# A change to a kernel

A Trainium2 kernel in raw Bass. Each change is traced through the code before it is run; then its result is given, and at the end why.

## The inputs

The reference program's inputs, by name, type and shape:

~~~text
x: float32 [8, 384, 32, 32]
L0_conv_ln_w: float32 [384]
L0_conv_ln_b: float32 [384]
L0_conv_in_proj_w: float32 [1536, 384]
L0_conv_conv_w: float32 [768, 3]
L0_conv_conv_b: float32 [768]
L0_conv_x_proj_w: float32 [56, 768]
L0_conv_dt_proj_w: float32 [768, 24]
L0_conv_dt_proj_b: float32 [768]
L0_conv_A_log: float32 [768, 16]
L0_conv_D: float32 [768]
L0_conv_out_proj_w: float32 [384, 768]
L0_conv_mlp_w1: float32 [1536, 384]
L0_conv_mlp_b1: float32 [1536]
L0_conv_mlp_w2: float32 [384, 1536]
L0_conv_mlp_b2: float32 [384]
L1_conv_gate_w: float32 [384, 4]
L1_conv_gate_b: float32 [4]
L1_conv_w1: float32 [4, 384, 384]
L1_conv_b1: float32 [4, 384]
L1_conv_w2: float32 [4, 384, 384]
L1_conv_b2: float32 [4, 384]
~~~

## The kernel

This version passes the check below. Parts that the changes do not touch are left out, as marked.

~~~python
from contextlib import ExitStack
import numpy as np
import concourse.bass as bass
from concourse import mybir
F32 = mybir.dt.float32
ALU = mybir.AluOpType
ACT = mybir.ActivationFunctionType
AX = mybir.AxisListType
P = 128
NB, C, L = 8, 384, 1024
T = 512
HALVES = L // T
NU = NB * HALVES
DI, NS, RANK = 768, 16, 24
NX = RANK + 2 * NS
HID = 4 * C
E, KTOP = 4, 2
KC, KD, KH = C // P, DI // P, HID // P
CH = T // P
G3 = 3
NG = KD // G3
# ... lines 22 to 27 stand in the diff
        self.b, self.half, self.n = b, half, b * HALVES + half
        self.static = isinstance(b, int)
    def ds(self):
        return bass.ds(self.b, 1)
class Event:
    def __init__(self, sem, per_unit, step=1, primed=False):
        self.sem, self.per_unit, self.step = sem, per_unit, step
# ... lines 35 to 37 left out
    def inc_by(self, instruction):
        instruction.then_inc(self.sem, self.step)
    def wait(self, eng, unit, i=None, back=0):
        i = self.per_unit - 1 if i is None else i
        if unit.static and unit.n < back:
            return
        eng.wait_ge(self.sem, unit.n * (self.per_unit * self.step)
                    + (self.base + (i + 1 - back * self.per_unit) * self.step))
def build(nc, a, out):
    with ExitStack() as ctx:
        def sem(name):
            return ctx.enter_context(nc.semaphore(name))
        x_d = a["x"].rearrange("b (k p) l -> b p k l", p=P)
        out_d = out.rearrange("b (k p) l -> b p k l", p=P)
        x1_t = nc.dram_tensor("x1_scratch", (NB, C, L), F32).ap()
        x1_d = x1_t.rearrange("b (k p) l -> b p k l", p=P)
        b_d = nc.dram_tensor("b_rows", (2, NS, T), F32).ap()
# ... lines 55 to 57 left out
        ident = keep("ident", [P, P])
        st1 = keep("st1", [P, NB, HALVES, KC, 6])
        gn0 = keep("gn0", [P, KC, NB, 2])
        eps = keep("eps", [P, 1])
        psum = [ctx.enter_context(nc.psum_tensor(f"bank{i}", [P, BANK], F32)) for i in range(8)]
# ... lines 63 to 66 left out
        self.sem, self.n, self.at = sem, 0, {}
    def add(self, instruction, mark=None):
# ... lines 69 to 78 left out
        for src, dst, mark in ((mv[:, :, :, 0], mean_ps, "mean"), (tmp, var_ps, "var")):
# ... lines 80 to 99 left out
def layer0(nc, outer, a, sem, psum, ident, st1, gn0, eps, x_d, x1_d, b_d):
    with ExitStack() as ctx:
        def sb(name, shape):
            return ctx.enter_context(nc.sbuf_tensor(name, shape, F32))
        w_in = sb("w_in", [P, KC, 2 * DI])
        w_xp = sb("w_xp", [P, KD, NX])
        w_dt = sb("w_dt", [P, DI])
        w_out = sb("w_out", [P, KD, C])
        conv_w = sb("conv_w", [P, KD, 3])
        conv_b = sb("conv_b", [P, KD])
        dt_b = sb("dt_b", [P, KD])
# ... lines 111 to 114 left out
        b_in = sb("b_in", [P, 2 * KD])
        b1 = sb("b1", [P, KH])
        b2 = sb("b2", [P, KC])
        mean_w = sb("mean_w", [P, P])
        wring = sb("wring", [P, 3, 768])
# ... lines 120 to 135 stand in the diff
        vv = sb("vv", [P, 2, G3, T])
        hh = sb("hh", [P, 2, G3, T])
        hl = sb("hl", [P, NS, KD])
        yy = sb("yy", [P, CH, DI])
        group = vv[:, :, :, :].rearrange("p a g t -> p (a g t)")[:, 0:KC * C].rearrange(
            "p (k c) -> p k c", k=KC)
        st0 = da[:, 0, 0, 0:KC * NB * HALVES * 6].rearrange(
# ... lines 143 to 149 stand in the diff
        s_small, s_group, s_big = sem("small"), sem("group"), sem("big")
        s_xs = [sem(f"stat_x{i}") for i in range(4)]
        s_in = sem("w_in_loaded")
        dv = Chain(sem("b1_dve"))
        s_bact, s_bpe = sem("b1_act"), sem("b1_pe")
        with nc.Block() as block:
            @block.vector
            def _(eng):
# ... lines 158 to 219 left out
        def ev(name, per_unit, step=1, primed=False):
            return Event(sem(name), per_unit, step, primed)
        e_bb = [ev(f"b_row{i}", NS // 4, 16) for i in range(4)]
        e_da, e_v, e_scan = ev("dA", SLOTS), ev("v", SLOTS), ev("scanned", SLOTS)
        e_ht, e_mac, e_hl = ev("hT", SLOTS * CH), ev("mac", SLOTS * CH), ev("h_last", SLOTS)
        e_yt, e_yz = ev("yT", KD), ev("y_skip", KD)
        e_zp, e_sz, e_gt = ev("z_proj", KD), ev("silu_z", KD), ev("gated", KD)
# ... lines 227 to 233 stand in the diff
        e_gn, e_mu, e_ce = ev("gn_applied", KC), ev("ln_mean", 1), ev("centred", KC)
        e_sq, e_var, e_rs = ev("squares", KC), ev("ln_var", 1), ev("ln_rstd", 2)
        e_xh = ev("xhat", KC)
        e_xm, e_xe, e_hi = ev("xm_proj", KD), ev("xm_copied", KD), ev("halo_in", 2)
        e_cv, e_hs, e_xc = ev("conv", 3 * KD), ev("halo_saved", 2), ev("xc", KD)
        e_xp, e_db, e_bw = ev("x_proj", 1), ev("dbc", 1), ev("b_stored", 1, 16)
# ... lines 240 to 279 stand in the diff
            n = k // NG
            if n == 0:
                e_bw.wait(eng, u)
            if n >= 4:
                e_v.wait(eng, u, NG * (n - 4) + NG - 1)
            else:
                e_v.wait(eng, u, NG * (n + NS - 4) + NG - 1, back=1)
            e_bb[n % 4].inc_by(eng.dma_start(
                bb[:, n % 4, :], b_d[u.half, n:n + 1, :].to_broadcast([P, T])))
        def scan_pool(eng, u, k):
            n, g = k // NG, k % NG
            if n == 0:
                e_w.wait(eng, u, G3 * g + G3 - 1)
            if g == 0:
                e_bb[n % 4].wait(eng, u, n // 4)
            if k >= 2:
                e_scan.wait(eng, u, k - 2)
# ... lines 297 to 303 stand in the diff
            if n == 0:
                e_dt.wait(eng, u, G3 * g + G3 - 1)
            if k >= 2:
                e_scan.wait(eng, u, k - 2)
            else:
# ... lines 309 to 315 stand in the diff
            n, g = k // NG, k % NG
            e_da.wait(eng, u, k)
            e_v.wait(eng, u, k)
            if k >= 2:
                e_ht.wait(eng, u, CH * (k - 2) + CH - 1)
                e_hl.wait(eng, u, k - 2)
            else:
                e_ht.wait(eng, u, CH * (SLOTS - 2 + k) + CH - 1, back=1)
                e_hl.wait(eng, u, SLOTS - 2 + k, back=1)
            for i in range(G3):
                j = G3 * g + i
                start = hl[:, n, j:j + 1] if u.half else 0.0
                ins = eng.tensor_tensor_scan(hh[:, k % 2, i, :], da[:, k % 2, i, :],
# ... lines 329 to 351 left out
        def scan_pe(eng, u, k):
            e_scan.wait(eng, u, k)
            for c in range(CH):
                if k >= 1:
                    e_mac.wait(eng, u, CH * (k - 1) + c)
                else:
                    e_mac.wait(eng, u, CH * (SLOTS - 1) + c, back=1)
                for i in range(G3):
                    ins = eng.transpose(ht[c][:, i * P:(i + 1) * P],
# ... lines 361 to 407 stand in the diff
                        e_zp.wait(eng, u, q)
                        e_sz.inc_by(eng.activation(hr[:, q % 3, :], bank("Z", q)[:, :], ACT.Silu,
                                                   bias=b_in[:, KD + q:KD + q + 1]))
                def dve(eng):
                    for q in range(j - 2, j + 1):
                        e_sz.wait(eng, u, q)
# ... lines 414 to 716 stand in the diff
                            for q in range(0, 2 * NG, NG):
                                scan_sync(eng, scan, q)
                        if k + 2 * NG < SLOTS and k % NG == 0:
                            scan_sync(eng, scan, k + 2 * NG)
                    if name == "pool":
                        scan_pool(eng, scan, k)
                    if name == "act":
                        scan_act(eng, scan, k)
                    if name == "dve":
# ... lines 726 to 742 stand in the diff
            with eng.Fori(0, NB - 1) as i:
                step(eng, name, scan=Unit(i, 1), posts=Unit(i, 0), pres=Unit(i + 1, 0))
                step(eng, name, scan=Unit(i + 1, 0), posts=Unit(i, 1), pres=Unit(i + 1, 1))
            step(eng, name, scan=Unit(NB - 1, 1), posts=Unit(NB - 1, 0))
            step(eng, name, posts=Unit(NB - 1, 1))
        with nc.Block() as block:
            @block.sync
            def _(eng):
# ... lines 751 to 753 left out
                e_st.wait(eng, Unit(NB - 1, 1))
# ... lines 755 to 766 left out
def layer1(nc, outer, a, sem, psum, ident, st1, eps, x1_d, w_d, out_d):
    with ExitStack() as ctx:
        def sb(name, shape):
            return ctx.enter_context(nc.sbuf_tensor(name, shape, F32))
        w1 = sb("w1e", [P, E, KC, C])
        w2 = sb("w2e", [P, E, KC, C])
        b1 = sb("b1e", [P, E, KC])
# ... lines 774 to 801 left out
        pres = sb("pres", [P, KTOP, E])
# ... lines 803 to 976 left out
        def ev(name, per_unit, step=1):
            return Event(sem(name), per_unit, step)
# ... lines 979 to 988 left out
        def wait_image(event, eng, b, back=0):
# ... lines 990 to 1131 left out
    w_m1 = l0("mlp_w1").reshape(KH // 2, 2, P, KC, P).transpose(0, 4, 1, 3, 2)
    w_m2 = l0("mlp_w2").reshape(KC, P, 2, KH // 2, P).transpose(0, 2, 4, 3, 1)
# ... lines 1134 to 1168 left out
~~~

## The check

Each version is built for the chip and then run in the instruction-level simulator with its race detector on. The run must end, and the outputs must be finite and agree with the reference within bounds. A version can fail by a data race, a semaphore race, a deadlock, NaN or inf, wrong values, a read of memory that it has not written, or a refusal by the build. The simulator fills memory that was never written with NaN and refuses most reads of bytes that still belong to an earlier tile. The race detector takes semaphore waits and drains, with what follows from them, as order. Queue order serves between TensorE's matmuls and transposes, except in the row-tile case below; on another engine it does not order a compute instruction's write after an earlier compute instruction's read, whatever the distance. It also counts as data races, when nothing orders them, two engines on one PSUM bank and 32-partition quadrant, reads included; two matmuls from different row tiles of one tiling mode into one bank and quadrant; and two Pool instructions in which different Q7 cores both read or both write the same 16 partitions, the cores being counted from each operand's start partition. A wait on an engine's compute instruction covers its earlier compute instructions. Most reads of SBUF or PSUM bytes last written under another tensor's name are refused, padding included.

## Change 1, to the kernel above

~~~diff
--- before.py
+++ after.py
@@ -22,6 +22,8 @@
 SLOTS = NS * NG
 GN_EPS, LN_EPS = 1e-5, 1e-5
 GN_CH = C // 32
+HH = KH // 2
+DENSE_SLOTS = SLOTS - 1
 BANK = 512
 class Unit:
     def __init__(self, b, half):
@@ -120,16 +122,14 @@
         xn = sb("xn", [P, 2, KC, T])
         xc = sb("xc", [P, 2, KD, T])
         hr = sb("hr", [P, 3, T])
-        tt = sb("tt", [P, KC, T])
         xr = sb("xr", [P, KC, T])
         xm = sb("xm", [P, 3, T + 2])
+        tt = xm[:, :, 0:T]
         halo = sb("halo", [P, KD, 2])
         rstd = sb("rstd", [P, T])
         dbc = sb("dbc", [P, T])
-        spa = sb("spa", [P, 2, T])
-        spb = sb("spb", [P, 2, T])
-        dt = sb("dt", [P, KD, T])
-        wu = sb("wu", [P, KD, T])
+        dt = sb("dt", [P, 2, KD, T])
+        wu = sb("wu", [P, 2, KD, T])
         ct = sb("ct", [P, 2, CH, NS])
         bb = sb("bb", [P, 4, T])
         da = sb("da", [P, 2, G3, T])
@@ -143,7 +143,7 @@
             "p (k b h s) -> p k b h s", k=KC, b=NB, h=HALVES)
         mv0 = da[:, 1, 0, 0:KC * NB * 2].rearrange("p (k b s) -> p k b s", k=KC, b=NB)
         tmp0 = da[:, 1, 1, 0:KC * NB].rearrange("p (k b) -> p k b", k=KC)
-        xs = [xn[:, 0, :, :], xn[:, 1, :, :], tt[:, :, :], xr[:, :, :]]
+        xs = [xn[:, 0, :, :], xn[:, 1, :, :], hr[:, :, :], xr[:, :, :]]
         small = [(conv_w, "conv_w"), (conv_b, "conv_b"), (dt_b, "dt_b"), (d_sk, "D"),
                  (a_neg, "A_log"), (ln_w, "ln_w"), (ln_b, "ln_b"), (b1, "mlp_b1"),
                  (b2, "mlp_b2")]
@@ -227,7 +227,7 @@
         e_op, e_t = ev("out_proj", KC), ev("t_copied", KC)
         e_m1, e_ge, e_m2 = (
             ev("mlp1", KH, primed=True), ev("gelu", KH), ev("mlp2", 2 * KC, primed=True))
-        e_x1, e_bn = ev("x1", KC), ev("x1_stats", KC, primed=True)
+        e_x1, e_bn = ev("x1", 2 * KC), ev("x1_stats", KC, primed=True)
         e_xr, e_st = ev("xr_loaded", 1, 16), ev("x1_stored", 1, 16, primed=True)
         e_ws = [ev(f"mlp_w{i}", 4, 16) for i in range(3)]
         e_xin = ev("x_loaded", 1, 16)
@@ -240,40 +240,41 @@
         e_ct, e_cc = ev("C_T", 1), ev("C_copied", 1)
         e_dp, e_sp = ev("dt_proj", KD), ev("softplus", 4 * KD)
         e_dt, e_w = ev("dt", KD), ev("dt_x", KD)
-        post_list = ([("Y", j, (e_yz, j)) for j in range(KD)]
-                     + [("Z", j, (e_sz, j)) for j in range(KD)]
-                     + [("O", m, (e_t, m)) for m in range(KC)]
-                     + [("M1", m, (e_ge, m)) for m in range(KH)]
-                     + [("M2", m, (e_x1, m)) for m in range(KC)])
-        pre_list = ([("MU", 0, (e_ce, KC - 1)), ("VAR", 0, (e_rs, 0))]
-                    + [("XM", j, (e_xe, j)) for j in range(KD)]
-                    + [("XP", 0, (e_db, 0)), ("CT", 0, (e_cc, 0))]
-                    + [("DT", j, (e_sp, 4 * j + 1)) for j in range(KD)])
-        post_pos = {(s[0], s[1]): i for i, s in enumerate(post_list)}
-        pre_pos = {(s[0], s[1]): i for i, s in enumerate(pre_list)}
+        order = ([("post", "Y", j, (e_yz, j)) for j in range(KD)]
+                 + [("post", "Z", j, (e_sz, j)) for j in range(KD)]
+                 + [("post", "O", m, (e_t, m)) for m in range(KC)]
+                 + [("post", "M1", m, (e_ge, m)) for m in (0, 1)]
+                 + [("pre", "MU", 0, (e_ce, KC - 1))]
+                 + [("post", "M1", m, (e_ge, m)) for m in (2, 3)]
+                 + [("pre", "VAR", 0, (e_rs, 0))]
+                 + [("post", "M1", m, (e_ge, m)) for m in (4, 5)]
+                 + [("post", "M2", m, (e_x1, m)) for m in range(KC)]
+                 + [("post", "M1", m, (e_ge, m)) for m in range(HH, KH)]
+                 + [("post", "M2", m, (e_x1, m)) for m in range(KC, 2 * KC)]
+                 + [("pre", "XM", j, (e_xe, j)) for j in range(KD)]
+                 + [("pre", "XP", 0, (e_db, 0)), ("pre", "CT", 0, (e_cc, 0))]
+                 + [("pre", "DT", j, (e_sp, 4 * j + 1)) for j in range(KD)])
         NDB = 4
-        dense = psum[4:8]
-        ht = psum[0:4]
+        place = {(s[1], s[2]): i for i, s in enumerate(order)}
+        dense, ht = psum[4:8], psum[0:4]
         def bank(name, i):
-            pos = post_pos.get((name, i), pre_pos.get((name, i)))
-            return dense[pos % NDB]
-        def bank_free(eng, unit, name, i):
-            if (name, i) in post_pos:
-                pos, own, other, back = post_pos[(name, i)], post_list, pre_list, -1
-                if unit.static and unit.n >= NU - 1:
-                    other, back = post_list, 1
+            return dense[place[(name, i)] % NDB]
+        def bank_free(eng, units, name, i):
+            pos = place[(name, i)]
+            same = [s for q, s in enumerate(order[:pos]) if q % NDB == pos % NDB and s[0] in units]
+            if same:
+                kind, _, _, (event, at) = same[-1]
+                event.wait(eng, units[kind], at)
+                return
+            if "pre" in units:
+                kind, unit, back = "pre", units["pre"], 1
+            elif units["post"].n + 1 < NU:
+                kind, unit, back = "pre", units["post"], -1
             else:
-                pos, own, other, back = pre_pos[(name, i)], pre_list, post_list, 2
-                if unit.static and unit.n < 2:
-                    other, back = pre_list, 1
-            if pos >= NDB:
-                event, at = own[pos - NDB][2]
-                event.wait(eng, unit, at)
-                return
-            before = [s for q, s in enumerate(other) if q % NDB == pos % NDB]
-            event, at = before[-1][2]
+                kind, unit, back = "post", units["post"], 1
+            same = [s for q, s in enumerate(order) if q % NDB == pos % NDB and s[0] == kind]
+            event, at = same[-1][3]
             event.wait(eng, unit, at, back=back)
-        scan_w = {}
         def scan_sync(eng, u, k):
             if k % NG:
                 return
@@ -297,7 +298,7 @@
             else:
                 e_scan.wait(eng, u, SLOTS - 2 + k, back=1)
             e_v.inc_by(eng.tensor_tensor(
-                vv[:, k % 2, :, :], wu[:, G3 * g:G3 * g + G3, :],
+                vv[:, k % 2, :, :], wu[:, u.half, G3 * g:G3 * g + G3, :],
                 bb[:, n % 4:n % 4 + 1, :].to_broadcast([P, G3, T]), ALU.mult))
         def scan_act(eng, u, k):
             n, g = k // NG, k % NG
@@ -309,7 +310,7 @@
                 e_scan.wait(eng, u, SLOTS - 2 + k, back=1)
             for i in range(G3):
                 j = G3 * g + i
-                ins = eng.activation(da[:, k % 2, i, :], dt[:, j, :], ACT.Exp,
+                ins = eng.activation(da[:, k % 2, i, :], dt[:, u.half, j, :], ACT.Exp,
                                      scale=a_neg[:, j, n:n + 1])
             e_da.inc_by(ins)
         def scan_dve(eng, u, k):
@@ -361,47 +362,51 @@
                                         hh[:, k % 2, i, c * P:(c + 1) * P], ident[:, :])
                 e_ht.inc_by(ins)
         def hid(u, m):
-            if m < KD:
-                return xc[:, u.half, m, :]
-            if m < KD + KC:
-                return xn[:, u.half, m - KD, :]
-            return hr[:, m - KD - KC, :]
+            return hr[:, m - HH, :] if HH <= m < HH + 3 else xc[:, u.half, m % 9, :]
         def stream(q):
-            return a["w_m1"][q] if q < KH // 2 else a["w_m2"][q - KH // 2]
+            h, r = q // 6, q % 6
+            return a["w_m1"][3 * h + r] if r < 3 else a["w_m2"][2 * (r - 3) + h]
         def stream_sync(eng, u, q):
+            h, r = (q - 3) // 6, (q - 3) % 6
             if q < 3:
-                e_m2.wait(eng, u, 2 * KC - 3 + q, back=1)
-            elif q < KH // 2 + 3:
-                e_m1.wait(eng, u, 2 * (q - 3) + 1)
+                e_m2.wait(eng, u, KC + q, back=1)
+            elif r < 3:
+                e_m1.wait(eng, u, HH * h + 2 * r + 1)
             else:
-                e_m2.wait(eng, u, q - 3 - KH // 2)
+                e_m2.wait(eng, u, KC * h + r - 3)
             e_ws[q % 3].inc_by(eng.dma_start(wring[:, q % 3, :], stream(q)))
-        def post(u):
-            st = []
+        def stages_of(units):
+            st = {}
+            u, v = units.get("post"), units.get("pre")
             def y_stage(j):
                 def pe(eng):
                     if j == 0:
                         e_mac.wait(eng, u)
-                    bank_free(eng, u, "Y", j)
+                    bank_free(eng, units, "Y", j)
                     for c in range(CH):
                         ins = eng.transpose(bank("Y", j)[:, c * P:(c + 1) * P],
                                             yy[:, c, j * P:(j + 1) * P], ident[:, :])
                     e_yt.inc_by(ins)
+                    yield 0.5
                 def dve(eng):
                     e_yt.wait(eng, u, j)
                     e_yz.inc_by(eng.scalar_tensor_tensor(
                         out=xc[:, u.half, j, :], in0=xc[:, u.half, j, :],
                         scalar=d_sk[:, j:j + 1], in1=bank("Y", j)[:, :],
                         op0=ALU.mult, op1=ALU.add))
-                return (0.5, {"pe": pe, "dve": dve})
+                st[("Y", j)] = (0.5, {"pe": (0, pe), "dve": (1, dve)})
             def z_stage(j):
                 def pe(eng):
-                    bank_free(eng, u, "Z", j)
+                    bank_free(eng, units, "Z", j)
                     for k in range(KC):
                         ins = eng.matmul(bank("Z", j)[:, :], w_in[:, k, DI + j * P:DI + (j + 1) * P],
                                          xn[:, u.half, k, :], start=(k == 0), stop=(k == KC - 1))
-                    e_zp.inc_by(ins)
+                        if k == KC - 1:
+                            e_zp.inc_by(ins)
+                        yield 1
                 def act(eng):
+                    if j == 2:
+                        last_pre(eng)
                     for q in range(j - 2, j + 1):
                         if q >= 3:
                             e_gt.wait(eng, u, q - 3)
@@ -414,303 +419,338 @@
                         e_yz.wait(eng, u, q)
                         e_gt.inc_by(eng.tensor_tensor(xc[:, u.half, q, :], xc[:, u.half, q, :],
                                                       hr[:, q % 3, :], ALU.mult))
-                return (3, {"pe": pe} | ({"act": act, "dve": dve} if j % 3 == 2 else {}))
+                st[("Z", j)] = (3, {"pe": (0, pe)}
+                                | ({"act": (1, act), "dve": (1, dve)} if j % 3 == 2 else {}))
+            def last_pre(eng):
+                if not (u.static and u.n >= NU - 1):
+                    e_dt.wait(eng, u, back=-1)
             def o_stage(m):
                 def pe(eng):
-                    bank_free(eng, u, "O", m)
+                    bank_free(eng, units, "O", m)
                     e_gt.wait(eng, u)
                     for k in range(KD):
                         ins = eng.matmul(bank("O", m)[:, :], w_out[:, k, m * P:(m + 1) * P],
                                          xc[:, u.half, k, :], start=(k == 0), stop=(k == KD - 1))
-                    e_op.inc_by(ins)
+                        if k == KD - 1:
+                            e_op.inc_by(ins)
+                        yield 1
                 def act(eng):
                     if m == 0:
                         e_m1.wait(eng, u, back=1)
                     e_op.wait(eng, u, m)
                     e_t.inc_by(eng.activation(tt[:, m, :], bank("O", m)[:, :], ACT.Copy))
-                return (6, {"pe": pe, "act": act})
+                st[("O", m)] = (6, {"pe": (0, pe), "act": (1, act)})
             def m1_stage(m):
+                q = m // 2 + (3 if m >= HH else 0)
                 def pe(eng):
-                    bank_free(eng, u, "M1", m)
+                    bank_free(eng, units, "M1", m)
                     if m == 0:
                         e_t.wait(eng, u)
                     if m % 2 == 0:
-                        e_ws[m // 2 % 3].wait(eng, u, m // 2 // 3)
-                    w = wring[:, m // 2 % 3, :].rearrange("p (m k c) -> p m k c", m=2, k=KC)
+                        e_ws[q % 3].wait(eng, u, q // 3)
+                    w = wring[:, q % 3, :].rearrange("p (m k c) -> p m k c", m=2, k=KC)
                     for k in range(KC):
                         ins = eng.matmul(bank("M1", m)[:, :], w[:, m % 2, k, :], tt[:, k, :],
                                          start=(k == 0), stop=(k == KC - 1))
-                    e_m1.inc_by(ins)
+                        if k == KC - 1:
+                            e_m1.inc_by(ins)
+                        yield 1
                 def act(eng):
-                    for q in range(m - 3, m + 1):
-                        e_m1.wait(eng, u, q)
-                        e_ge.inc_by(eng.activation(hid(u, q), bank("M1", q)[:, :], ACT.Gelu,
-                                                   bias=b1[:, q:q + 1]))
-                return (3, {"pe": pe} | ({"act": act} if m % 4 == 3 else {}))
-            def m2_stage(m):
+                    if m == HH + 2 and v:
+                        e_var.wait(eng, v)
+                    if m == KH - 1:
+                        e_m2.wait(eng, u, KC - 1)
+                    for i in range(m - 2, m + 1):
+                        e_m1.wait(eng, u, i)
+                        e_ge.inc_by(eng.activation(hid(u, i), bank("M1", i)[:, :], ACT.Gelu,
+                                                   bias=b1[:, i:i + 1]))
+                st[("M1", m)] = (3, {"pe": (0, pe)} | ({"act": (1, act)} if m % 3 == 2 else {}))
+            def m2_stage(i):
+                h, m = i // KC, i % KC
+                q = 3 + 6 * h + m
                 def pe(eng):
-                    bank_free(eng, u, "M2", m)
-                    for h in range(2):
-                        q = KH // 2 + 2 * m + h
-                        e_ws[q % 3].wait(eng, u, q // 3)
+                    bank_free(eng, units, "M2", i)
+                    e_ws[q % 3].wait(eng, u, q // 3)
+                    w = wring[:, q % 3, :].rearrange("p (k c) -> p k c", k=HH)
+                    for k in range(HH):
                         if m == 0:
-                            e_ge.wait(eng, u, 6 * h + 5)
-                        w = wring[:, q % 3, :].rearrange("p (k c) -> p k c", k=6)
-                        for k in range(6):
-                            ins = eng.matmul(bank("M2", m)[:, :], w[:, k, :], hid(u, 6 * h + k),
-                                             start=(h + k == 0), stop=(h == 1 and k == 5))
-                        e_m2.inc_by(ins)
+                            e_ge.wait(eng, u, HH * h + k)
+                        ins = eng.matmul(bank("M2", i)[:, :], w[:, k, :], hid(u, HH * h + k),
+                                         start=(k == 0), stop=(k == HH - 1))
+                        if k == HH - 1:
+                            e_m2.inc_by(ins)
+                        yield 1
                 def dve(eng):
-                    if m == 0:
+                    if i == 0:
                         e_xr.wait(eng, u)
-                    e_m2.wait(eng, u, 2 * m + 1)
-                    e_x1.inc_by(eng.scalar_tensor_tensor(
-                        out=xr[:, m, :], in0=bank("M2", m)[:, :], scalar=b2[:, m:m + 1],
-                        in1=xr[:, m, :], op0=ALU.add, op1=ALU.add))
+                    e_m2.wait(eng, u, i)
+                    if h == 0:
+                        e_x1.inc_by(eng.scalar_tensor_tensor(
+                            out=xr[:, m, :], in0=bank("M2", i)[:, :], scalar=b2[:, m:m + 1],
+                            in1=xr[:, m, :], op0=ALU.add, op1=ALU.add))
+                        return
                     e_x1.wait(eng, u, m)
+                    e_x1.inc_by(eng.tensor_tensor(xr[:, m, :], xr[:, m, :], bank("M2", i)[:, :],
+                                                  ALU.add))
+                    e_x1.wait(eng, u, i)
                     e_bn.inc_by(eng.bn_stats(
                         st1[:, u.ds(), u.half, m, :].rearrange("p o s -> p (o s)"), xr[:, m, :]))
-                return (12, {"pe": pe, "dve": dve})
-            def dma_stage(q):
+                st[("M2", i)] = (HH, {"pe": (0, pe), "dve": (1, dve)})
+            def load_x():
                 def sync(eng):
-                    stream_sync(eng, u, q)
-                return (0, {"sync": sync})
-            def load_xr():
+                    e_zp.wait(eng, v, back=2)
+                    e_xin.inc_by(eng.dma_start(xn[:, v.half, :, :], x_half(x_d, v)))
+                def dve(eng):
+                    e_xin.wait(eng, v)
+                    for k in range(KC):
+                        s = [gn0[:, k, v.ds(), i] for i in range(2)]
+                        e_gn.inc_by(eng.tensor_scalar(
+                            xn[:, v.half, k, :], xn[:, v.half, k, :], s[0], s[1],
+                            ALU.subtract, ALU.mult))
+                return sync, dve
+            def mu_stage():
+                def pe(eng):
+                    bank_free(eng, units, "MU", 0)
+                    e_gn.wait(eng, v)
+                    for k in range(KC):
+                        ins = eng.matmul(bank("MU", 0)[:, :], mean_w[:, :], xn[:, v.half, k, :],
+                                         start=(k == 0), stop=(k == KC - 1))
+                    e_mu.inc_by(ins)
+                    yield 3
+                def dve(eng):
+                    e_mu.wait(eng, v)
+                    for k in range(KC):
+                        e_ce.inc_by(eng.tensor_tensor(xn[:, v.half, k, :], xn[:, v.half, k, :],
+                                                      bank("MU", 0)[:, :], ALU.subtract))
+                def act(eng):
+                    e_gt.wait(eng, v, back=2)
+                    for k in range(KC):
+                        e_ce.wait(eng, v, k)
+                        e_sq.inc_by(eng.activation(hr[:, k, :], xn[:, v.half, k, :], ACT.Square))
+                st[("MU", 0)] = (3, {"pe": (0, pe), "dve": (1, dve), "act": (1, act)})
+            def var_stage():
+                def pe(eng):
+                    bank_free(eng, units, "VAR", 0)
+                    for k in range(KC):
+                        e_sq.wait(eng, v, k)
+                        ins = eng.matmul(bank("VAR", 0)[:, :], mean_w[:, :], hr[:, k, :],
+                                         start=(k == 0), stop=(k == KC - 1))
+                    e_var.inc_by(ins)
+                    yield 3
+                def act(eng):
+                    e_xh.wait(eng, v, back=1)
+                    e_var.wait(eng, v)
+                    e_rs.inc_by(eng.activation(rstd[:, :], bank("VAR", 0)[:, :], ACT.Ln,
+                                               bias=eps[:, 0:1]))
+                    e_rs.wait(eng, v, 0)
+                    e_rs.inc_by(eng.activation(rstd[:, :], rstd[:, :], ACT.Exp, scale=-0.5))
+                def dve(eng):
+                    e_rs.wait(eng, v)
+                    for k in range(KC):
+                        e_xh.inc_by(eng.tensor_tensor(xn[:, v.half, k, :], xn[:, v.half, k, :],
+                                                      rstd[:, :], ALU.mult))
+                st[("VAR", 0)] = (3, {"pe": (0, pe), "act": (1, act), "dve": (2, dve)})
+            def xm_stage(j):
+                q = j // 3
+                def pe(eng):
+                    bank_free(eng, units, "XM", j)
+                    e_xh.wait(eng, v)
+                    for k in range(KC):
+                        ins = eng.matmul(bank("XM", j)[:, :], w_in[:, k, j * P:(j + 1) * P],
+                                         xn[:, v.half, k, :], start=(k == 0), stop=(k == KC - 1))
+                        if k == KC - 1:
+                            e_xm.inc_by(ins)
+                        yield 1
+                def act(eng):
+                    if q:
+                        e_hs.wait(eng, v, 0)
+                        e_cv.wait(eng, v, 8)
+                    elif j == 0:
+                        e_hs.wait(eng, v, back=1)
+                        e_cv.wait(eng, v, back=1)
+                        e_dt.wait(eng, v, back=1)
+                        e_m1.wait(eng, v, back=2)
+                    e_xm.wait(eng, v, j)
+                    e_xe.inc_by(eng.activation(xm[:, j % 3, 2:T + 2], bank("XM", j)[:, :],
+                                               ACT.Identity, bias=b_in[:, j:j + 1]))
+                def dve(eng):
+                    edge = xm[:, :, 0:2]
+                    if q:
+                        e_cv.wait(eng, v, 8)
+                    else:
+                        e_cv.wait(eng, v, back=1)
+                        e_m1.wait(eng, v, back=2)
+                    if v.half:
+                        e_hs.wait(eng, v, q, back=1)
+                        ins = eng.tensor_copy(edge, halo[:, 3 * q:3 * q + 3, :])
+                    else:
+                        ins = eng.memset(edge, 0.0)
+                    e_hi.inc_by(ins)
+                    e_xe.wait(eng, v, j)
+                    e_hi.wait(eng, v, q)
+                    e_hs.inc_by(eng.tensor_copy(halo[:, 3 * q:3 * q + 3, :], xm[:, :, T:T + 2]))
+                    if q:
+                        e_xc.wait(eng, v, 2)
+                    else:
+                        e_m2.wait(eng, v, back=2)
+                    for tap in range(3):
+                        for i in range(3 * q, 3 * q + 3):
+                            src = xm[:, i % 3, 2 - tap:T + 2 - tap]
+                            w = conv_w[:, i, 2 - tap:3 - tap]
+                            if tap == 0:
+                                ins = eng.tensor_scalar(hr[:, i % 3, :], src, w, None, ALU.mult)
+                            else:
+                                e_cv.wait(eng, v, 9 * q + 3 * (tap - 1) + i % 3)
+                                ins = eng.scalar_tensor_tensor(
+                                    out=hr[:, i % 3, :], in0=src, scalar=w, in1=hr[:, i % 3, :],
+                                    op0=ALU.mult, op1=ALU.add)
+                            e_cv.inc_by(ins)
+                def silu(eng):
+                    if q == 0:
+                        e_m2.wait(eng, v, back=2)
+                    for i in range(3 * q, 3 * q + 3):
+                        e_cv.wait(eng, v, 9 * q + 6 + i % 3)
+                        e_xc.inc_by(eng.activation(xc[:, v.half, i, :], hr[:, i % 3, :], ACT.Silu,
+                                                   bias=conv_b[:, i:i + 1]))
+                st[("XM", j)] = (3, {"pe": (0, pe), "act": (1, act)}
+                                 | ({"dve": (1, dve), "act2": (2, silu)} if j % 3 == 2 else {}))
+            def xp_stage():
+                def pe(eng):
+                    bank_free(eng, units, "XP", 0)
+                    for k in range(KD):
+                        e_xc.wait(eng, v, k)
+                        ins = eng.matmul(bank("XP", 0)[0:NX, :], w_xp[:, k, :],
+                                         xc[:, v.half, k, :], start=(k == 0), stop=(k == KD - 1))
+                        if k == KD - 1:
+                            e_xp.inc_by(ins)
+                        yield 1
+                def act(eng):
+                    e_bw.wait(eng, v, back=1)
+                    e_dp.wait(eng, v, back=1)
+                    e_ct.wait(eng, v, back=1)
+                    e_xp.wait(eng, v)
+                    e_db.inc_by(eng.activation(dbc[0:NX, :], bank("XP", 0)[0:NX, :], ACT.Copy))
                 def sync(eng):
-                    e_st.wait(eng, u, back=1)
-                    e_bn.wait(eng, u, back=1)
-                    e_xr.inc_by(eng.dma_start(xr[:, :, :], x_half(x_d, u)))
-                return (0, {"sync": sync})
-            def store_x1():
-                def sync(eng):
-                    e_x1.wait(eng, u)
-                    e_st.inc_by(eng.dma_start(x_half(x1_d, u), xr[:, :, :]))
-                return (0, {"sync": sync})
-            st.append(load_xr())
-            st += [y_stage(j) for j in range(KD)]
-            st += [dma_stage(q) for q in range(3)]
-            st += [z_stage(j) for j in range(KD)]
-            st += [o_stage(m) for m in range(KC)]
-            for m in range(KH):
-                st.append(m1_stage(m))
-                if m % 2:
-                    st.append(dma_stage(m // 2 + 3))
-            for m in range(KC):
-                st.append(m2_stage(m))
-                if m == 0:
-                    st += [dma_stage(9), dma_stage(10)]
-                if m == 1:
-                    st += [dma_stage(11)]
-            st.append(store_x1())
-            return st
+                    e_db.wait(eng, v)
+                    e_bw.inc_by(eng.dma_start(b_d[v.half, :, :], dbc[RANK:RANK + NS, :]))
+                st[("XP", 0)] = (6, {"pe": (0, pe), "act": (0, act), "sync": (1, sync)})
+            def ct_stage():
+                def pe(eng):
+                    e_db.wait(eng, v)
+                    bank_free(eng, units, "CT", 0)
+                    for c in range(CH):
+                        ins = eng.transpose(bank("CT", 0)[:, c * P:(c + 1) * P],
+                                            dbc[:, c * P:(c + 1) * P], ident[:, :])
+                    e_ct.inc_by(ins)
+                    yield 0.5
+                def dve(eng):
+                    e_ct.wait(eng, v)
+                    c_t = bank("CT", 0)[:, :].rearrange("p (c r) -> p c r", c=CH)
+                    e_cc.inc_by(eng.tensor_copy(ct[:, v.half, :, :], c_t[:, :, RANK + NS:NX]))
+                st[("CT", 0)] = (0.5, {"pe": (0, pe), "dve": (1, dve)})
+            def dt_stage(j):
+                def pe(eng):
+                    bank_free(eng, units, "DT", j)
+                    e_dp.inc_by(eng.matmul(bank("DT", j)[:, :], w_dt[:, j * P:(j + 1) * P],
+                                           dbc[:, :], start=True, stop=True))
+                    yield 1
+                sa, sb_ = tt[:, j % 3, :], hr[:, j % 3, :]
+                def act(eng):
+                    if j >= 3:
+                        e_dt.wait(eng, v, j - 3)
+                    e_dp.wait(eng, v, j)
+                    ps = bank("DT", j)[:, :]
+                    e_sp.inc_by(eng.activation(sb_, ps, ACT.Abs, bias=dt_b[:, j:j + 1]))
+                    e_sp.inc_by(eng.activation(sa, ps, ACT.Identity, bias=dt_b[:, j:j + 1]))
+                    e_sp.wait(eng, v, 4 * j)
+                    e_sp.inc_by(eng.activation(sb_, sb_, ACT.Exp, scale=-1.0))
+                    e_sp.wait(eng, v, 4 * j + 2)
+                    e_sp.inc_by(eng.activation(sb_, sb_, ACT.Ln, bias=1.0))
+                def dve(eng):
+                    if j == 0:
+                        e_da.wait(eng, v, back=2)
+                        e_v.wait(eng, v, back=2)
+                    e_sp.wait(eng, v, 4 * j + 3)
+                    e_dt.inc_by(eng.scalar_tensor_tensor(
+                        out=dt[:, v.half, j, :], in0=sa, scalar=0.0, in1=sb_,
+                        op0=ALU.max, op1=ALU.add))
+                    e_dt.wait(eng, v, j)
+                    e_w.inc_by(eng.tensor_tensor(wu[:, v.half, j, :], dt[:, v.half, j, :],
+                                                 xc[:, v.half, j, :], ALU.mult))
+                st[("DT", j)] = (1, {"pe": (0, pe), "act": (0, act), "dve": (1, dve)})
+            def load_xr(eng):
+                e_st.wait(eng, u, back=1)
+                e_bn.wait(eng, u, back=1)
+                e_xr.inc_by(eng.dma_start(xr[:, :, :], x_half(x_d, u)))
+            def store_x1(eng):
+                e_x1.wait(eng, u)
+                e_st.inc_by(eng.dma_start(x_half(x1_d, u), xr[:, :, :]))
+            loads = {}
+            if u:
+                for j in range(KD):
+                    y_stage(j)
+                    z_stage(j)
+                for m in range(KC):
+                    o_stage(m)
+                for m in range(KH):
+                    m1_stage(m)
+                for i in range(2 * KC):
+                    m2_stage(i)
+                loads[("Y", 0)] = [load_xr] + [lambda eng, q=q: stream_sync(eng, u, q)
+                                               for q in range(3)]
+                for q in range(3, 12):
+                    h, r = (q - 3) // 6, (q - 3) % 6
+                    at = ("M1", HH * h + 2 * r + 1) if r < 3 else ("M2", KC * h + r - 3)
+                    loads[at] = [lambda eng, q=q: stream_sync(eng, u, q)]
+                loads[("M2", 2 * KC - 1)] = [store_x1]
+            if v:
+                sync, gn = load_x()
+                mu_stage()
+                var_stage()
+                for j in range(KD):
+                    xm_stage(j)
+                xp_stage()
+                ct_stage()
+                for j in range(KD):
+                    dt_stage(j)
+                before = ("O", 0) if u else ("MU", 0)
+                loads.setdefault(before, []).append(sync)
+                st[before][1]["dve0"] = (0 if u else -1, gn)
+            return st, loads
         def x_half(d, u):
             s = slice(u.half * T, (u.half + 1) * T)
             if u.static:
                 return d[u.b, :, :, s]
             return d[u.ds(), :, :, s].rearrange("o p k l -> (o p) k l")
-        def pre_front(u):
-            st = []
-            def load():
-                def sync(eng):
-                    e_m2.wait(eng, u, back=2)
-                    e_xin.inc_by(eng.dma_start(xn[:, u.half, :, :], x_half(x_d, u)))
-                def dve(eng):
-                    e_xin.wait(eng, u)
-                    for k in range(KC):
-                        s = [gn0[:, k, u.ds(), i] for i in range(2)]
-                        e_gn.inc_by(eng.tensor_scalar(
-                            xn[:, u.half, k, :], xn[:, u.half, k, :], s[0], s[1],
-                            ALU.subtract, ALU.mult))
-                return (0, {"sync": sync, "dve": dve})
-            def mu_stage():
-                def pe(eng):
-                    bank_free(eng, u, "MU", 0)
-                    e_gn.wait(eng, u)
-                    for k in range(KC):
-                        ins = eng.matmul(bank("MU", 0)[:, :], mean_w[:, :], xn[:, u.half, k, :],
-                                         start=(k == 0), stop=(k == KC - 1))
-                    e_mu.inc_by(ins)
-                def dve(eng):
-                    e_mu.wait(eng, u)
-                    for k in range(KC):
-                        e_ce.inc_by(eng.tensor_tensor(xn[:, u.half, k, :], xn[:, u.half, k, :],
-                                                      bank("MU", 0)[:, :], ALU.subtract))
-                def act(eng):
-                    for k in range(KC):
-                        e_ce.wait(eng, u, k)
-                        e_sq.inc_by(eng.activation(hr[:, k, :], xn[:, u.half, k, :], ACT.Square))
-                return (3, {"pe": pe, "dve": dve, "act": act})
-            def var_stage():
-                def pe(eng):
-                    bank_free(eng, u, "VAR", 0)
-                    for k in range(KC):
-                        e_sq.wait(eng, u, k)
-                        ins = eng.matmul(bank("VAR", 0)[:, :], mean_w[:, :], hr[:, k, :],
-                                         start=(k == 0), stop=(k == KC - 1))
-                    e_var.inc_by(ins)
-                def act(eng):
-                    e_xh.wait(eng, u, back=1)
-                    e_var.wait(eng, u)
-                    e_rs.inc_by(eng.activation(rstd[:, :], bank("VAR", 0)[:, :], ACT.Ln,
-                                               bias=eps[:, 0:1]))
-                    e_rs.wait(eng, u, 0)
-                    e_rs.inc_by(eng.activation(rstd[:, :], rstd[:, :], ACT.Exp, scale=-0.5))
-                def dve(eng):
-                    e_rs.wait(eng, u)
-                    for k in range(KC):
-                        e_xh.inc_by(eng.tensor_tensor(xn[:, u.half, k, :], xn[:, u.half, k, :],
-                                                      rstd[:, :], ALU.mult))
-                return (3, {"pe": pe, "act": act, "dve": dve})
-            def xm_stage(j):
-                q = j // 3
-                def pe(eng):
-                    bank_free(eng, u, "XM", j)
-                    e_xh.wait(eng, u)
-                    for k in range(KC):
-                        ins = eng.matmul(bank("XM", j)[:, :], w_in[:, k, j * P:(j + 1) * P],
-                                         xn[:, u.half, k, :], start=(k == 0), stop=(k == KC - 1))
-                    e_xm.inc_by(ins)
-                def act(eng):
-                    if q:
-                        e_hs.wait(eng, u, 0)
-                        e_cv.wait(eng, u, 8)
-                    else:
-                        e_hs.wait(eng, u, back=1)
-                        e_cv.wait(eng, u, back=1)
-                    e_xm.wait(eng, u, j)
-                    e_xe.inc_by(eng.activation(xm[:, j % 3, 2:T + 2], bank("XM", j)[:, :],
-                                               ACT.Identity, bias=b_in[:, j:j + 1]))
-                def dve(eng):
-                    edge = xm[:, :, 0:2]
-                    js = range(3 * q, 3 * q + 3)
-                    if q:
-                        e_cv.wait(eng, u, 8)
-                    else:
-                        e_cv.wait(eng, u, back=1)
-                    if u.half:
-                        e_hs.wait(eng, u, q, back=1)
-                        ins = eng.tensor_copy(edge, halo[:, 3 * q:3 * q + 3, :])
-                    else:
-                        ins = eng.memset(edge, 0.0)
-                    e_hi.inc_by(ins)
-                    e_xe.wait(eng, u, j)
-                    e_hi.wait(eng, u, q)
-                    e_hs.inc_by(eng.tensor_copy(halo[:, 3 * q:3 * q + 3, :], xm[:, :, T:T + 2]))
-                    if q:
-                        e_xc.wait(eng, u, 2)
-                    for tap in range(3):
-                        for i in js:
-                            src = xm[:, i % 3, 2 - tap:T + 2 - tap]
-                            w = conv_w[:, i, 2 - tap:3 - tap]
-                            if tap == 0:
-                                ins = eng.tensor_scalar(hr[:, i % 3, :], src, w, None, ALU.mult)
-                            else:
-                                e_cv.wait(eng, u, 9 * q + 3 * (tap - 1) + i % 3)
-                                ins = eng.scalar_tensor_tensor(
-                                    out=hr[:, i % 3, :], in0=src, scalar=w, in1=hr[:, i % 3, :],
-                                    op0=ALU.mult, op1=ALU.add)
-                            e_cv.inc_by(ins)
-                def act_silu(eng):
-                    for i in range(3 * q, 3 * q + 3):
-                        e_cv.wait(eng, u, 9 * q + 6 + i % 3)
-                        e_xc.inc_by(eng.activation(xc[:, u.half, i, :], hr[:, i % 3, :], ACT.Silu,
-                                                   bias=conv_b[:, i:i + 1]))
-                return (3, {"pe": pe, "act": act}
-                        | ({"dve": dve, "act2": act_silu} if j % 3 == 2 else {}))
-            st.append(load())
-            st.append((0, {"gap": 1}))
-            st.append(mu_stage())
-            st.append((0, {"gap": 2}))
-            st.append(var_stage())
-            st.append((0, {"gap": 2}))
-            st += [xm_stage(j) for j in range(KD)]
-            return st
-        def pre_back(u):
-            def pe(eng):
-                bank_free(eng, u, "XP", 0)
-                for k in range(KD):
-                    e_xc.wait(eng, u, k)
-                    ins = eng.matmul(bank("XP", 0)[0:NX, :], w_xp[:, k, :], xc[:, u.half, k, :],
-                                     start=(k == 0), stop=(k == KD - 1))
-                e_xp.inc_by(ins)
-                e_db.wait(eng, u)
-                for j in range(KD):
-                    if j == 1:
-                        bank_free(eng, u, "CT", 0)
-                        for c in range(CH):
-                            ins = eng.transpose(bank("CT", 0)[:, c * P:(c + 1) * P],
-                                                dbc[:, c * P:(c + 1) * P], ident[:, :])
-                        e_ct.inc_by(ins)
-                    bank_free(eng, u, "DT", j)
-                    e_dp.inc_by(eng.matmul(bank("DT", j)[:, :], w_dt[:, j * P:(j + 1) * P],
-                                           dbc[:, :], start=True, stop=True))
-            def act(eng):
-                e_bw.wait(eng, u, back=1)
-                e_dp.wait(eng, u, back=1)
-                e_ct.wait(eng, u, back=1)
-                e_xp.wait(eng, u)
-                e_db.inc_by(eng.activation(dbc[0:NX, :], bank("XP", 0)[0:NX, :], ACT.Copy))
-                for j in range(KD):
-                    if j >= 2:
-                        e_dt.wait(eng, u, j - 2)
-                    else:
-                        e_dt.wait(eng, u, KD - 2 + j, back=1)
-                    e_dp.wait(eng, u, j)
-                    ps, sa, sb_ = bank("DT", j)[:, :], spa[:, j % 2, :], spb[:, j % 2, :]
-                    e_sp.inc_by(eng.activation(sb_, ps, ACT.Abs, bias=dt_b[:, j:j + 1]))
-                    e_sp.inc_by(eng.activation(sa, ps, ACT.Identity, bias=dt_b[:, j:j + 1]))
-                    e_sp.wait(eng, u, 4 * j)
-                    e_sp.inc_by(eng.activation(sb_, sb_, ACT.Exp, scale=-1.0))
-                    e_sp.wait(eng, u, 4 * j + 2)
-                    e_sp.inc_by(eng.activation(sb_, sb_, ACT.Ln, bias=1.0))
-            def dve(eng):
-                e_da.wait(eng, u, back=1)
-                e_v.wait(eng, u, back=1)
-                for j in range(KD):
-                    e_sp.wait(eng, u, 4 * j + 3)
-                    e_dt.inc_by(eng.scalar_tensor_tensor(
-                        out=dt[:, j, :], in0=spa[:, j % 2, :], scalar=0.0, in1=spb[:, j % 2, :],
-                        op0=ALU.max, op1=ALU.add))
-                    if j >= 1:
-                        times_x(eng, j - 1)
-                    if j == 2:
-                        e_ct.wait(eng, u)
-                        c_t = bank("CT", 0)[:, :].rearrange("p (c r) -> p c r", c=CH)
-                        e_cc.inc_by(eng.tensor_copy(ct[:, u.half, :, :], c_t[:, :, RANK + NS:NX]))
-                times_x(eng, KD - 1)
-            def times_x(eng, j):
-                e_dt.wait(eng, u, j)
-                e_w.inc_by(eng.tensor_tensor(wu[:, j, :], dt[:, j, :], xc[:, u.half, j, :],
-                                             ALU.mult))
-            def sync(eng):
-                e_db.wait(eng, u)
-                e_bw.inc_by(eng.dma_start(b_d[u.half, :, :], dbc[RANK:RANK + NS, :]))
-            return {"pe": pe, "act": act, "dve": dve, "sync": sync}
-        def plan(stages):
-            gaps = sum(s[1]["gap"] for s in stages if "gap" in s[1])
-            total = sum(s[0] for s in stages)
-            per = total / max(SLOTS - 3 - gaps, 1)
-            at = {e: [[] for _ in range(SLOTS + 4)] for e in ("pe", "act", "dve", "sync")}
-            done, extra = 0.0, 0
-            for work, parts in stages:
-                if "gap" in parts:
-                    extra += parts["gap"]
+        def step(eng, name, scan=None, posts=None, pres=None):
+            units = {k: x for k, x in (("post", posts), ("pre", pres)) if x}
+            st, loads = stages_of(units)
+            total = sum(s[0] for s in st.values())
+            per = total / DENSE_SLOTS
+            end = SLOTS + 6
+            at = [[] for _ in range(end)]
+            pe_parts, done, latest = [], 0.0, 0
+            for _, sname, i, _ in order:
+                if (sname, i) not in st:
                     continue
-                slot = int(done / per) + extra
+                work, parts = st[(sname, i)]
                 done += work
-                for e, f in parts.items():
-                    if e == "pe" or e == "sync":
-                        at[e][slot].append(f)
-                    elif e == "act2":
-                        at["act"][slot + 2].append(f)
-                    else:
-                        at[e][slot + 1].append(f)
-            return at
-        def step(eng, name, scan=None, posts=None, pres=None):
-            stages = (post(posts) if posts else []) + (pre_front(pres) if pres else [])
-            at = plan(stages)[name] if name != "pool" else None
-            tables = name == "act"
-            for k in range(SLOTS + 4):
+                slot = min(int((done - 1e-6) / per), SLOTS - 1)
+                if name == "pe":
+                    pe_parts.append(parts["pe"][1])
+                for e, (lag, f) in sorted(parts.items(), key=lambda x: x[0][-1] != "0"):
+                    if e.rstrip("02") == name and e != "pe":
+                        latest = max(slot + lag, latest)
+                        at[latest].append(f)
+                if name == "sync":
+                    for f in loads.get((sname, i), []):
+                        at[slot].append(f)
+            if name == "pe":
+                def run():
+                    for f in pe_parts:
+                        yield from f(eng)
+                work_left, spent = run(), 0.0
+            for k in range(end):
                 if scan and k < SLOTS:
                     if name == "sync":
                         if k == 0:
@@ -726,17 +766,20 @@
                         scan_dve(eng, scan, k)
                     if name == "pe":
                         scan_pe(eng, scan, k)
-                if at:
-                    for f in at[k]:
-                        f(eng)
+                for f in at[k]:
+                    f(eng)
+                if name == "pe":
+                    while spent < (k + 1) * per or k == end - 1:
+                        w = next(work_left, None)
+                        if w is None:
+                            break
+                        spent += w
                 if scan and name == "dve" and k < SLOTS:
                     if k >= 1:
                         mac_dve(eng, scan, k - 1)
                     last_dve(eng, scan, k)
                     if k == SLOTS - 1:
                         mac_dve(eng, scan, k)
-            if pres and name != "pool":
-                pre_back(pres)[name](eng)
         def program(eng, name):
             step(eng, name, pres=Unit(0, 0))
             step(eng, name, scan=Unit(0, 0), pres=Unit(0, 1))
~~~

### Trace

1. The hunks in order.
 - Constants: HH = 6, DENSE_SLOTS = SLOTS-1 (SLOTS = 16*2 = 32, so 31).
 - Buffers: `tt` becomes a view of `xm[:, :, 0:T]`; spa and spb go; `dt` and `wu` double by half.
 - Statistics: `xs[2]` becomes `hr`.
 - Events: `e_x1` becomes 2*KC = 6 per unit.
 - Order and `bank_free`: one merged list, indexed mod 4 over psum[4:8].
 - scan_pool and scan_act: index `u.half`.
 - `hid`, `stream`, `stream_sync`: the MLP in two halves, hidden tiles in xc and hr.
 - Stages: Y, Z, O, M1, M2, then load, MU, VAR, XM, XP, CT, DT, now interleaved.
 - `step`: new slot placement; PE generator paced by work.

2. Space. Removed per partition: tt 3*512*4 = 6144 B, spa and spb 4096 B each, 14336 B together. Added: dt and wu one more 6*512*4 = 12288 B each, 24576 B. Growth is 10240 B; the left-out tensors prevent a total. Known large ones: w_in 18432, w_xp 1344, w_dt 3072, w_out 9216, wring 9216, xn 12288, xc 24576, hr 6144, xr 6144, xm 6168, rstd and dbc 4096, dt and wu 49152, bb 8192, da, vv and hh 12288 each, yy 12288, st0 inside da. This is about 207 KB, plus ht in PSUM and small items, st1 4608*... (8*2*3*6*4 = 1152 B). The limit is about 208 KiB.

3. Sum in bytes. 18432+1344+3072+9216+9216 = 41280. NX = 56, KD*56*4 = 1344 stands. xn 12288, xc 24576, hr 6144, xr 6144: 90432. xm 3*514*4 = 6168: 96600. rstd, dbc 4096: 100696. dt, wu 49152: 149848. ct 2*4*16*4 = 512, bb 8192: 158552. da, vv, hh 36864: 195416. da is [P,2,3,512] = 12288, confirmed. yy 4*768*4 = 12288: 207704. hl 16*6*4 = 384: 208088. mean_w 512, ident 512: 209112. st1 1152, gn0 3*8*2*4 = 192, eps 4: 210460. conv_w 72, conv_b 24, dt_b 24, halo 48, b_in 48, b1 48, b2 12: 210736. Left-out D, A_log (6*16*4 = 384), ln_w, ln_b about 24 more: near 211170. That leaves about 1.6 KB under about 212,800. w_in is KC*1536*4 = 18432, right. Padding per small tensor, if 32 B, adds a few hundred. It fits on the printed lines, narrowly; the left-out lines 55 to 57 and 111 to 114 could hold more small tensors.

4. Banks. Positions: Y 0-5, Z 6-11, O 12-14, M1 0,1 at 15,16, MU 17, M1 2,3 at 18,19, VAR 20, M1 4,5 at 21,22, M2 0-2 at 23-25, M1 6-11 at 26-31, M2 3-5 at 32-34, XM 35-40, XP 41, CT 42, DT 43-48. M1 2 (18, bank 2) waits on O 2 (14). VAR (20) waits M1 1 (16, e_ge 1). M2 1 (24, bank 0) waits VAR's event (e_rs, 0) on unit pre: the Ln read, which is the bank's only reader. MU's event is e_ce KC-1, its last reader. For Y 0 with pre present, bank 0's last pre entry is DT at 48 (j=5), back 1: the previous step's pre, correct. The event for DT is e_sp 4j+1, and both PSUM readers (Abs, Identity) are done by then. Final step (post only, n = 15): its kind is "post", back=1, bank 0: position 32, M2 3, e_x1 3. The previous step had scan (7,1) and posts (7,0), no pre, so its last occupants are post's. Step with posts 14: n+1 = 15 < 16, kind pre, back -1: unit 15's pre, done one step before. This closes.

5. Pre-only steps. Unit 0 has no predecessor: wait back=1 with static n 0 returns. MU at bank 1, VAR at bank 0, XM from 35 (bank 3). Unit 1 pre in step 2 waits on unit 0's last. The prologue's PSUM users are behind its block. In step 2 CT (42, bank 2) sees XM 38 same bank; fine.

6. xm as tt. O 0's Copy overwrites xm after unit n+1's pre used it (pre n+1 ran the step before, posts n now). Readers: the conv of unit n+1, and DT's `sa`. `last_pre` at Z j==2 on ACT waits `e_dt` unit n+1 complete; e_dt's first instruction reads sa and sb_. DVE conv earlier is covered by order, since e_dt follows. Halo copy too. The O copies come later on ACT. `e_m1.wait(back=1)` guards tt against M1 of n-1. Closed. For n=15 static, `last_pre` is skipped as there is no unit 16; xm then last served unit 15's DT, waited on in posts 14, and posts 14's M1 by e_m1.

7. XM writing xm while M1 reads it: pre unit v = n+2, `e_m1.wait(eng, v, back=2)` requires all M1 of n on ACT (j==0) and DVE (q==0). Unit 0 and 1 skip; XM act also waits e_dt back=1, for sa. DVE's edge write of columns 0:2: columns 0,1 belong to tt and to sa; e_m1 covers tt, but sa of v-1 is read by DVE's own e_dt instruction. This is a write after a read on one DVE queue, which the detector does not order. The waits in DVE: `e_cv.wait(back=1)` and `e_m1.wait(back=2)`. M1 of v-2 began after e_t of v-2, whose ACT instructions followed `last_pre`, e_dt of v-1. So closed transitively for v >= 2. For v = 1, back=2 returns. Are there others?

8. Unit 1, step 2. DVE before XM q=0 edge: e_gn, MU dve, VAR dve, then edge. The edge write `memset` or tensor_copy for half 1 is `tensor_copy(edge, halo)`. Unit 0's last reads of sa: e_dt 3..5 of unit 0, in tt[:, 0..2, :]. The read ordering must come from a DVE wait following something after e_dt of unit 0. Waits on DVE between: scan_dve of unit 0 waits e_v and e_da in step 2; e_v comes from Pool, which waits `e_w.wait(eng, u, G3*g+G3-1)`, and e_da waits e_dt G3*g+2. For k=1 (g=1), ACT waits e_dt 5 of unit 0, then e_da k=1; DVE scan k=1 waits e_da 1. The XM slot comes much later: in a pre-only-plus-scan step total = 3+3+18+6+0.5+6 = 36.5, per 1.18; MU at slot 2, XM j=2 at about slot 12, past k=1. Closed. Also `e_hs.wait(v, q, back=1)` adds nothing needed.

9. hr. In step 2 MU act squares unit 1 into hr while unit 0's DT sb_ was there: `e_gt.wait(back=2)` returns for n=1. hr readers of unit 0's DT: DVE e_dt. ACT's own waits: MU act waits e_ce of unit 1, at slot 3, on DVE after e_dt 5 in queue; a wait covers earlier instructions of that engine. Closed. ACT Square after e_dt, and hr write after PE var reads: conv on DVE waits e_xe, after e_xh, after e_var. Closed. For v >= 2, hr in MU at order 17 versus Z's hr: e_gt back=2 is all of n's gating. The M1 hid use of hr begins at m 6..8, waiting `e_var`. Closed. Conv into hr: DVE waits e_m2 back=2 over hr readers. Silu waits likewise. DT's sb_ on ACT after Silu reads of hr: same ACT engine, Silu read then Abs write. e_dp follows e_db, XP, e_xc: e_dp 0 wait reaches PE, which waited e_xc 5. Closed. Z's Silu writes hr after e_dt by last_pre at j==2. Closed.

10. hid in xc[u.half]: m 0..5 to slots 0..5, written after M1, where O's reads of xc ended before e_op, e_t. m 9,10,11 to xc 0..2: M1 m==11 act waits e_m2 2, first half done. m 6..8 hr. xc for pre v (same half): Silu waits e_m2 back=2; Pre v+... e_w of n reads xc long before. Closed.

11. xn. Load for v waits e_zp back=2, all Z of n; XM's reads of n came earlier on PE. The sync at ("O",0) precedes nothing blocking: st[before] "dve0" at O 0's slot. Sync order: load_xr waits e_st, e_bn n-1, both from the earlier step. Closed for deadlock.

12. x1: M2 h=0 writes xr, e_x1 0..2; h=1 waits e_x1 m, adds, then bn_stats waits e_x1 i. The bank event for M2 i is e_x1 i. Increments are in order 0..5; e_bn is 3. Store waits e_x1 5. xr reload waits e_st and e_bn. Closed.

13. Weights: ring q order 3h+..: q 0-2 M1 h0, 3-5 M2 h0, 6-8 M1 h1, 9-11 M2 h1. `stream_sync` q=3: e_m1 1 ; q=6: r=3, e_m2 0; q=9: h=1, e_m1 7. q<3 back=1: e_m2 KC+q = 3..5. `stream` r>=3 yields w_m2[2m+h]: row order (m, h), matching transpose(0,2,...) with shape [KC,2,P,KH/2,P]. M2 parts use start and stop per half. Loads at M2 2 issue q=8. Closed. Primed e_m1 and e_m2: base is left out; increments still 12 and 6 per unit.

14. Deadlock on queue orders. ACT: `latest` is monotone; M1 m=2 act (order 18) needs M1 0..2, while PE's M1 2 follows MU, which needs e_gn from DVE at O 0. M1 3 at bank 3 waits O? position 19 waits 15 = M1 0, e_ge 0. e_ge 0 is issued in the m=2 group at ACT, needing e_m1 0: PE has issued M1 0 (15) before 19. VAR (20) waits M1 1: same group. VAR needs e_sq, issued by MU act, placed before M1 2 act in order. M1 4 (21) bank 1 waits MU. M1 5 (22) waits M1 2. M2 0 (23) waits M1 3 (19): e_ge 3 in the m=5 group. Fine. Position 27 M1 7 waits M2 0; M1 8 (28) waits M2 1 (24); M1 9 (29) waits M2 2 (25); M1 10 (30) waits M1 6 (26), group m=8 fine; M1 11 waits M1 7. Z: Z 0..2 at 6-8; Z 3 (9) waits Y 5; Z 4 (10) waits Z 0, silu group j=2. Fine. XM 4 (39) waits XM 0. XM silu "act2": lag 2, held monotone by `latest`; XM 2 at 37: act2 at slot+2, then XM 3 act comes after it in order and waits e_cv 8, fine. DVE XM 2 waits e_xe 2, at same slot. The sort key `x[0][-1] != "0"` puts dve0 first. DT: act j>=3 waits e_dt j-3, dve j waits e_sp. Fine.

15. Scan interplay. ACT at slot k issues scan_act k then dense stages; dense stages wait on PE or DVE work at possibly later loop slots. PE's loop at k first issues scan_pe k, waiting e_scan k and e_mac k-1. DVE issues scan k, dense, then mac k-1. A dense ACT item at slot s needs PE work placed within slot s-1 or s; PE dense through slot s requires scan k ≤ s on DVE, needing e_da s from ACT, issued before its dense. With lag 1, ACT at s+1 needs PE through slot s. XP act and DT act have lag 0: ACT at slot s waits e_dp, PE at slot s after scan_pe s, needing DVE scan s, da s issued already on ACT before its dense. DVE dense at s-1 precedes scan s. Work chunks can spill, as PE stops once spent reaches (k+1)*per, and slot uses the stage's end, so the finishing chunk lies in slot k. Closed.

16. dt and wu by half. DT of v writes dt[v.half] while scan of v-1 reads the other half; v-2's reads: e_da and e_v back=2 waited at j==0. `e_w` reads of dt by DVE itself of v-2 precede e_w, e_v. Closed. Loop units' half is an int, so `u.half` is static. yy: Y 0 on PE reads yy after e_mac of u; the next scan's mac writes yy. Its guard lies in the left-out lines 329 to 351, presumably e_yt, unchanged in count.

17. b_d and dbc. XP now runs inside the scan step: e_bw for v, b_d[v.half], read by scan v-2 same half, finished a step earlier? bb loads of v-2 completed when e_bb was waited by Pool, whose e_v reaches DVE. The store waits e_db of v; e_db waits e_xp, chained to posts of v-2, which follow e_mac of v-2, after its scans. For v=1 the half differs from 0. Sync's bb wait for `e_bw` of the scan unit precedes it. ct[v.half] read by mac of v-2 on DVE: written by DVE; e_ct chain passes e_mac of v-2 through Y 0. Closed. dbc's waits on e_bw, e_dp, e_ct back=1 stand.

18. Prologue aliasing: xs[2] = hr[:, :, :], shape [P,3,T] with KC = 3, matching. hr's first block use ends at the barrier.

19. Forecast: every new access examined closes. The riskiest is tt over xm, closed by `last_pre`'s `e_dt.wait(eng, u, back=-1)` and `e_m1.wait(eng, v, back=2)`. The residual doubts are the narrow SBUF total and the left-out waits. A pass is expected.

Verdict before the run: it passes the check (chance of passing: 70 in 100).

### Result

The version deadlocked.

~~~text
DeadlockException: Deadlock detected!
simulate(): machine quiescent with 5 timeline(s) still parked — deadlock:
  Core 0: DVE waits for ACT, ACT waits for DVE.
  The program has branches, so an instruction said to be still to come may never run.
  Core 0: DVE is stuck at I-4597 (EventSemaphore, just before kernel.py:329): dA (Sem115) is 63 and must be >= 64. ACT I-1577 (Activation, kernel.py:313) adds 1 on each pass of its loop, and ACT is stuck in that loop at I-2014; 95 more instructions would add to it.
  Core 0: ACT is stuck at I-2014 (EventSemaphore, just before kernel.py:663): dt (Sem159) is 13 and must be >= 14. DVE I-4569 (TensorScalarPtr, kernel.py:674) adds 1 on each pass of its loop, and DVE is stuck in that loop at I-4597; 11 more instructions would add to it.
  Core 0: SP is stuck at I-549 (DMACopy, kernel.py:288): v (Sem116) is 64 and must be >= 66. PL I-848 (TensorTensor, kernel.py:300) adds 1 on each pass of its loop, and PL is stuck in that loop at I-12152; 95 more instructions would add to it.
  Core 0: PE is stuck at I-8428 (RegisterAlu, just before kernel.py:361): scanned (Sem117) is 63 and must be >= 64. DVE I-3489 (TensorScalarPtr, kernel.py:329) adds 1 on each pass of its loop, and DVE is stuck in that loop at I-4597; 95 more instructions would add to it.
  Core 0: PL is stuck at I-12152 (FusedRegOps, just before kernel.py:300): dt_x (Sem160) is 13 and must be >= 15. DVE I-4573 (TensorTensor, kernel.py:678) adds 1 on each pass of its loop, and DVE is stuck in that loop at I-4597; 11 more instructions would add to it.
~~~

## Trying a fix

DVE waits for `dA` 64, the last scan slot (31) of unit 1. ACT waits for `dt` 14, which is 2 * 6 + 2: in `dt_stage` for unit 2, j = 4 waits for `e_dt` 1. The full step holds 147.5 of work over 31 slots, about 4.758 each. The DT stages end at 142.5 to 147.5, so j = 0 gets slot 29 and j = 1 to 5 get slot 30. The changed entry `"act": (0, act), "dve": (1, dve)` puts ACT's j = 4 in slot 30 but DVE's j = 1 in slot 31, behind scan 31; ACT would issue `dA` 31 only after j = 4. A repair must give ACT's part the same lag as DVE's. Lag 0 for DVE fails: PE's scan 30 needs `mac_dve` 29, issued after DVE's dense work.

~~~diff
--- before.py
+++ after.py
@@ -678,5 +678,5 @@
                     e_w.inc_by(eng.tensor_tensor(wu[:, v.half, j, :], dt[:, v.half, j, :],
                                                  xc[:, v.half, j, :], ALU.mult))
-                st[("DT", j)] = (1, {"pe": (0, pe), "act": (0, act), "dve": (1, dve)})
+                st[("DT", j)] = (1, {"pe": (0, pe), "act": (1, act), "dve": (1, dve)})
             def load_xr(eng):
                 e_st.wait(eng, u, back=1)
~~~

ACT's j = 1 to 5 move to slot 31, after `scan_act` 31, so DVE passes scan 31 and supplies `e_dt`. PE's DT 5 in slot 30 waits for `e_sp` 5 from ACT's slot 31; that needs only `e_scan` 29 and an earlier projection, so no cycle returns. Counts, buffers and the order of dense ACT work stay. The remaining risk is a race or a tail-step fault that the deadlock hid; a pass is likely. Chance of passing: 80 in 100.

The patched version passed the check.

The run confirms that the common lag removes the deadlock, and no second fault showed; it is a simulator result, the patched version was not run on a chip. The patch cures the fault. It gives up some earlier placement of ACT's DT parts before `scan_act` 31. "A repair must give ACT's part the same lag" is too strong: delaying only j = 3 to 5 breaks the cycle. "Needs only `e_scan` 29" omits ACT's earlier slots.

## Why change 1 failed

The rule, from the code: each queue issues slot by slot, scan first, dense parts after, on DVE then `mac_dve`, so a dense wait on another engine must have its producer ahead of any scan that needs the waiting engine's later scan. Before the change `pre_back` ran after the whole slot loop, with all scan work already issued.

A chip would hang too: the Trainium skill's big-picture page gives each engine its own stream, synchronised only by semaphores, and its PSUM page makes the queues of ACT and DVE strict FIFO. Not run on a chip.

The trace in hindsight. Step 14 closed with "DT: act j>=3 waits e_dt j-3, dve j waits e_sp. Fine." It tested list order, not the slots in which the two queues place those parts. Step 15 raised exactly the right hazard, lag 0 on ACT, but followed only `e_dp` from PE; `e_dt` from DVE at lag 1 was not put against `scan_dve`'s `e_da.wait(eng, u, k)`. "Closed" there is false.

Slots were computed only for the step of step 8, total 36.5, where DT stages lie about 0.85 slot apart: j = 1 falls in slot 27, its DVE part in 28, and j = 4 in slot 30. That step is safe. In the full step the stages lie about 0.21 slot apart. Summing its `st` entries and dividing by `DENSE_SLOTS` would have shown j = 1 and j = 4 in one slot.

Step 15 also treated the lag as the placement; `latest` pushes XP's ACT part from slot 29 to 30. Its "the finishing chunk lies in slot k" is not exact either: in the full step PE has spent 142.5 after DT 0, below the 142.74 that ends slot 29, so it issues DT 1 in slot 29 although that stage is counted in slot 30. This is earlier than assumed and did no harm.

To carry over. When stages are placed in slots by accumulated work and carry per-engine lags, compute the slots for the busiest step as well. For every wait on an earlier stage's result, check that its producer is not queued behind an instruction that needs, directly or through other engines, something the waiting engine issues only after that wait.
